# A change to a kernel

A Trainium2 kernel in Tile for eight cores. Each change is traced through the code before it is run; then its result is given, and at the end why.

## The inputs

From the reference program:

~~~python
kernel_name = 'mk_xattn_ffn_d2_seqx_r8_c124a0'
~~~

The reference program's inputs, by name, type and shape, before any split over the cores:

~~~text
x: bfloat16 [16, 128, 256]
ctx_512: bfloat16 [16, 128, 64]
L0_ffn_expert_bias: bfloat16 [8]
L0_ffn_gate_w: bfloat16 [8, 256]
L0_ffn_w1: bfloat16 [8, 128, 256]
L0_ffn_w2: bfloat16 [8, 256, 128]
L0_ffn_w3: bfloat16 [8, 128, 256]
L0_ffn_sw1: bfloat16 [128, 256]
L0_ffn_sw2: bfloat16 [256, 128]
L0_ffn_sw3: bfloat16 [128, 256]
L1_xattn_Wq: bfloat16 [256, 256]
L1_xattn_Wkv_expand: bfloat16 [512, 64]
L1_xattn_Wout: bfloat16 [256, 256]
L1_ffn_w1: bfloat16 [1024, 256]
L1_ffn_w2: bfloat16 [256, 1024]
~~~

## The kernel

This version passes the check below.

~~~python
import concourse.tile as tile
import concourse.bass as bass
from concourse import mybir
A = mybir.AluOpType
AF = mybir.ActivationFunctionType
AX = mybir.AxisListType
F32 = mybir.dt.float32
BF = mybir.dt.bfloat16
F16 = mybir.dt.float16
U32 = mybir.dt.uint32
C8 = ("core_a", "core_b", "hbm")
MAGIC = 12582912.0
NEG = -30000.0
def input_shard_spec():
    return {"x": (C8, None, None), "ctx_512": (C8, None, None)}
def kernel(tc, ins, outs):
    nc = tc.nc
    ins = {k: (v[:, :, :] if len(v.shape) == 3 else v[:, :] if len(v.shape) == 2 else v[:]) for k, v in ins.items()}
    with tc.sbuf_pool(name="sb", bufs=1) as sb, tc.psum_pool(name="ps", bufs=1) as ps:
        def T(shape, dt, name):
            return sb.tile(shape, dt, name=name)
        def P2(dt=F32):
            return ps.tile([128, 1024], F32, name="sc", tag="sc", bufs=2)
        def P1(shape, dt=F32):
            return ps.tile(shape, dt, name="m", tag="m", bufs=4)
        steps = []
        def at(t, fn):
            steps.append((t, len(steps), fn))
        dcopy = nc.vector.tensor_copy
        acopy = nc.scalar.copy
        x = [T([128, 256], BF, f"x{b}") for b in range(2)]
        ct = T([128, 2, 64], BF, "ct")
        gw = T([8, 256], BF, "gw")
        bias = T([128, 8], BF, "bias")
        wkv = T([128, 4, 64], BF, "wkv")
        f1 = T([128, 8, 256], BF, "f1")
        f2 = T([128, 2, 1024], BF, "f2")
        w1T = T([128, 2, 1024], BF, "w1T")
        w3T = T([128, 2, 1024], BF, "w3T")
        swT = T([128, 2, 2, 128], BF, "swT")
        w2T = T([128, 1, 2048], BF, "w2T")
        sw2T = T([128, 1, 256], BF, "sw2T")
        wqT = T([128, 2, 256], BF, "wqT")
        woT = T([128, 2, 256], BF, "woT")
        def loads():
            nc.sync.dma_start(out=x[0][:], in_=ins["x"][0])
            nc.scalar.dma_start(out=ct[:], in_=ins["ctx_512"].rearrange("b t d -> t b d"))
            nc.sync.dma_start(out=x[1][:], in_=ins["x"][1])
            nc.sync.dma_start(out=f1[:], in_=ins["L1_ffn_w1"].rearrange("(b p) d -> p b d", p=128))
            nc.sync.dma_start(out=f2[:], in_=ins["L1_ffn_w2"].rearrange("(b p) d -> p b d", p=128))
            nc.scalar.dma_start(out=gw[:], in_=ins["L0_ffn_gate_w"])
            nc.scalar.dma_start(out=bias[:], in_=ins["L0_ffn_expert_bias"].partition_broadcast(128))
            nc.scalar.dma_start(out=wkv[:], in_=ins["L1_xattn_Wkv_expand"].rearrange("(b p) l -> p b l", p=128))
            nc.sync.dma_start_transpose(out=w1T[:], in_=ins["L0_ffn_w1"].rearrange("e h d -> (e h) d"))
            nc.sync.dma_start_transpose(out=w3T[:], in_=ins["L0_ffn_w3"].rearrange("e h d -> (e h) d"))
            nc.sync.dma_start_transpose(out=swT[:, :, 0, :], in_=ins["L0_ffn_sw1"])
            nc.sync.dma_start_transpose(out=swT[:, :, 1, :], in_=ins["L0_ffn_sw3"])
            nc.sync.dma_start_transpose(out=w2T[:], in_=ins["L0_ffn_w2"].rearrange("e d h -> (e d) h"))
            nc.sync.dma_start_transpose(out=sw2T[:], in_=ins["L0_ffn_sw2"])
            nc.sync.dma_start_transpose(out=wqT[:], in_=ins["L1_xattn_Wq"])
            nc.sync.dma_start_transpose(out=woT[:], in_=ins["L1_xattn_Wout"])
        at(0, loads)
        idf = T([128, 128], F16, "idf")
        idb = T([128, 128], BF, "idb")
        mh = T([128, 1], F32, "mh")
        eps = T([128, 1], F32, "eps")
        wz = T([128, 1], F32, "wz")
        cm = [T([128, 4, 256], BF, f"cm{b}") for b in range(2)]
        v0 = T([128, 2, 8, 9], BF, "v0")
        v1 = T([128, 2, 16, 17], BF, "v1")
        iot = T([128, 8], F32, "iot")
        cb = T([128, 128], BF, "cb")
        def consts():
            nc.vector.memset(eps[:], 1e-5)
            nc.scalar.activation(wz[:], eps[:], AF.Ln)
            nc.scalar.activation(wz[:], wz[:], AF.Exp)
            nc.vector.memset(cm[0][:], 0.0)
            nc.vector.memset(cm[1][:], 0.0)
            nc.vector.memset(v0[:], 1.0)
            nc.gpsimd.memset(idf[:], 0.0)
            nc.gpsimd.affine_select(out=idf[:], in_=idf[:], compare_op=A.not_equal, fill=1.0, base=0, pattern=[[-1, 128]], channel_multiplier=1)
            nc.gpsimd.tensor_copy(idb[:], idf[:])
            nc.gpsimd.memset(mh[:], -0.5)
            nc.gpsimd.memset(cb[:], 0.0)
            nc.gpsimd.affine_select(out=cb[:], in_=cb[:], compare_op=A.is_ge, fill=NEG, base=0, pattern=[[1, 128]], channel_multiplier=-1)
            nc.gpsimd.iota(iot[:], pattern=[[1, 8]], base=0, channel_multiplier=0, allow_small_or_imprecise_dtypes=True)
        at(0.1, consts)
        def ln(b, xin, nm, t, mode):
            st = T([128, 6], F32, f"st{nm}{b}")
            mv = T([128, 2], F32, f"mv{nm}{b}")
            rs = T([128, 1], F32, f"rs{nm}{b}")
            ve = T([128, 1], F32, f"ve{nm}{b}")
            def stats():
                nc.vector.bn_stats(out=st[:], in_=xin)
                nc.vector.bn_aggr(out=mv[:], in_=st[:])
                if mode == "pool":
                    nc.gpsimd.tensor_tensor(out=ve[:], in0=mv[:, 1:2], in1=eps[:], op=A.add)
                    nc.gpsimd.tensor_tensor(out=rs[:], in0=ve[:], in1=mh[:], op=A.pow)
            def root():
                nc.scalar.activation(ve[:], mv[:, 1:2], AF.Ln, bias=eps[:])
                nc.scalar.activation(rs[:], ve[:], AF.Exp, scale=-0.5)
            at(t, stats)
            if mode != "pool":
                at(t + 0.5, root)
            return mv, rs
        def layernorm(b, xin, nm, t, mode):
            mv, rs = ln(b, xin, nm, t, mode)
            xn = T([128, 256], F16, f"xn{nm}{b}")
            at(t + 0.9, lambda: nc.vector.tensor_scalar(out=xn[:], in0=xin, scalar1=mv[:, 0:1], scalar2=rs[:], op0=A.subtract, op1=A.mult))
            return xn
        def transp(b, src, nm, dt, ident, t, eng, n=2, dte=0.3):
            o = T([128, n, 128], dt, f"T{nm}{b}")
            h = {}
            def pe():
                h["p"] = pt = P1([128, n, 128], dt)
                for k in range(n):
                    nc.tensor.transpose(pt[:, k, :], src[:, k * 128:(k + 1) * 128], ident[:])
            at(t, pe)
            at(t + dte, lambda: eng(o[:], h["p"][:]))
            return o
        ctv = ct[:].rearrange("p b (k d) -> p b k d", d=8)
        kT0 = [[T([128, 4, 128], BF, f"kT0{b}{t}") for t in range(2)] for b in range(2)]
        def cprep(b, t0, engs):
            def cmk():
                for g in range(4):
                    nc.gpsimd.tensor_copy(cm[b][:, g, :].rearrange("p (k g d) -> p k g d", g=4, d=8)[:, :, g, :], ctv[:, b])
            at(t0, cmk)
            for t in range(2):
                h = {}
                def pe(t=t, h=h):
                    h["p"] = pt = P1([128, 4, 128], BF)
                    for g in range(4):
                        nc.tensor.transpose(pt[:, g, :], cm[b][:, g, t * 128:(t + 1) * 128], idb[:])
                at(t0 + 0.4 + 0.3 * t, pe)
                at(t0 + 0.7 + 0.3 * t, lambda t=t, h=h: engs[t](kT0[b][t][:], h["p"][:]))
        cprep(0, 2.6, (acopy, acopy))
        cprep(1, 3.5, (dcopy, dcopy))
        def vprep():
            nc.gpsimd.tensor_copy(v0[:, :, :, 0:8], ctv)
            nc.gpsimd.memset(v1[:], 1.0)
        at(3.6, vprep)
        qT = []
        for b in range(2):
            xn = layernorm(b, x[b][:], "a", 2.5 + 0.45 * b, "act")
            qT.append(transp(b, xn, "q", F16, idf, 3.7 + 0.45 * b, dcopy))
        E0 = [[[T([128, 2, 4, 128], F16, f"E0{b}{t}{r}") for r in range(2)] for t in range(2)] for b in range(2)]
        x1 = [T([128, 256], F32, f"x1{b}") for b in range(2)]
        def attn0(b):
            h = {}
            def alloc():
                h["po"] = P1([128, 32, 9])
            def scores(t, rp):
                sc = P2()
                scv = sc[:].rearrange("p (r g q) -> p r g q", r=2, g=4)
                for g in range(4):
                    for r2 in range(2):
                        r = (rp * 2 + r2) * 32
                        nc.tensor.matmul(scv[:, r2, g, :], lhsT=kT0[b][t][r:r + 32, g, :], rhs=qT[b][r:r + 32, t, :], start=True, stop=True)
                nc.scalar.activation(E0[b][t][rp][:], scv, AF.Exp, scale=float(8 ** -0.5))
            def pv(t, rp):
                po = h["po"]
                for r2 in range(2):
                    for g in range(4):
                        kv = t * 4 + rp * 2 + r2
                        nc.tensor.matmul(po[:, kv * 4 + g, :], lhsT=E0[b][t][rp][:, r2, g, :], rhs=v0[:, b, kv, :], start=True, stop=True)
            t0 = 4.4 + 3.6 * b
            at(t0, alloc)
            for i, (t, rp) in enumerate(((0, 0), (0, 1), (1, 0), (1, 1))):
                at(t0 + 0.9 * i, lambda t=t, rp=rp: scores(t, rp))
                at(t0 + 0.9 * i + 1.35, lambda t=t, rp=rp: pv(t, rp))
            rz = T([128, 32], F32, f"rz0{b}")
            o = T([128, 32, 8], F32, f"o0{b}")
            def norm():
                po = h["po"]
                nc.vector.reciprocal(out=rz[:], in_=po[:, :, 8])
                nc.vector.tensor_tensor(out=o[:], in0=po[:, :, 0:8], in1=rz[:].unsqueeze(2).to_broadcast([128, 32, 8]), op=A.mult)
                nc.vector.tensor_tensor(out=x1[b][:], in0=o[:].rearrange("p a d -> p (a d)"), in1=x[b][:], op=A.add)
            at(t0 + 4.2, norm)
        attn0(0)
        attn0(1)
        gT = T([128, 2, 8], BF, "gT")
        bias2 = T([128, 8], F32, "bias2")
        ctT = T([64, 2, 128], BF, "ctT")
        wkvT = T([64, 4, 128], BF, "wkvT")
        pm = T([128, 2], F32, "pm")
        kT1 = T([128, 2, 2, 2, 128], BF, "kT1")
        def gprep():
            ptg = P1([128, 2, 8], BF)
            for k in range(2):
                nc.tensor.transpose(ptg[:, k, :], gw[:, k * 128:(k + 1) * 128], idb[0:8, 0:8])
            dcopy(gT[:], ptg[:])
            nc.vector.tensor_scalar_add(out=bias2[:], in0=bias[:], scalar1=0.5)
            nc.vector.tensor_reduce(out=pm[:], in_=idf[:].rearrange("p (a r c) -> p r a c", r=2, c=16), axis=AX.XY, op=A.add)
        at(5.3, gprep)
        def kv1a():
            ptc = P1([64, 2, 128], BF)
            for b in range(2):
                nc.tensor.transpose(ptc[:, b, :], ct[:, b, :], idb[:])
            dcopy(ctT[:], ptc[:])
            ptw = P1([64, 4, 128], BF)
            for j in range(4):
                nc.tensor.transpose(ptw[:, j, :], wkv[:, j, :], idb[:])
            dcopy(wkvT[:], ptw[:])
        at(5.6, kv1a)
        hk = {}
        def kv1b():
            hk["pk"] = pk = P1([128, 2, 256])
            for t in range(2):
                nc.tensor.matmul(pk[:, t, :], lhsT=wkvT[:, t, :], rhs=ctT[:].rearrange("p b k -> p (b k)"), start=True, stop=True)
            hk["pv"] = pv = P1([128, 2, 256])
            for b in range(2):
                nc.tensor.matmul(pv[:, b, :], lhsT=ctT[:, b, :], rhs=wkvT[:, 2:4, :].rearrange("p j c -> p (j c)"), start=True, stop=True)
        at(6.5, kv1b)
        def kv1c():
            for par in range(2):
                nc.vector.tensor_scalar(out=kT1[:, par].rearrange("p t b k -> p (t b k)"), in0=hk["pk"][:].rearrange("p t k -> p (t k)"), scalar1=pm[:, par:par + 1], scalar2=None, op0=A.mult)
            dcopy(v1[:, :, :, 0:16], hk["pv"][:].rearrange("p b (h d) -> p b h d", d=16))
        at(6.8, kv1c)
        def ternary(w, nblk, ncol, nm, tsum, tcmp, cmp_eng, tsub, dt_cmp):
            asum = T([128, nblk], F32, f"as{nm}")
            s = T([128, nblk], F32, f"s{nm}")
            th = T([128, nblk], F32, f"th{nm}")
            nth = T([128, nblk], F32, f"nth{nm}")
            a = T([128, nblk, ncol], BF, f"ta{nm}")
            c = T([128, nblk, ncol], BF, f"tb{nm}")
            q = T([128, nblk * ncol], BF, f"tq{nm}")
            o = T([128, 16, 128], BF, f"tT{nm}")
            hb = nblk // 2
            for i in range(2):
                at(tsum + 1.1 * i, lambda i=i: nc.vector.tensor_reduce(out=asum[:, i * hb:(i + 1) * hb], in_=w[:, i * hb:(i + 1) * hb], axis=AX.X, op=A.add, apply_absolute_value=True))
            def sc():
                nc.gpsimd.tensor_scalar(out=s[:], in0=asum[:], scalar1=1.0 / ncol, scalar2=1e-5, op0=A.mult, op1=A.max)
                nc.gpsimd.tensor_scalar(out=th[:], in0=s[:], scalar1=0.5, scalar2=None, op0=A.mult)
                nc.gpsimd.tensor_scalar(out=nth[:], in0=s[:], scalar1=-0.5, scalar2=None, op0=A.mult)
            at(tsum + 2.3, sc)
            for j in range(nblk):
                def cmp(j=j):
                    cmp_eng.tensor_scalar(out=a[:, j], in0=w[:, j], scalar1=th[:, j:j + 1], scalar2=s[:, j:j + 1], op0=A.is_gt, op1=A.mult)
                    cmp_eng.tensor_scalar(out=c[:, j], in0=w[:, j], scalar1=nth[:, j:j + 1], scalar2=s[:, j:j + 1], op0=A.is_lt, op1=A.mult)
                at(tcmp + dt_cmp * j, cmp)
            av = a[:].rearrange("p j c -> p (j c)")
            cv = c[:].rearrange("p j c -> p (j c)")
            for i in range(4):
                at(tsub + 1.0 * i, lambda i=i: nc.gpsimd.tensor_tensor(out=q[:, i * 512:(i + 1) * 512], in0=av[:, i * 512:(i + 1) * 512], in1=cv[:, i * 512:(i + 1) * 512], op=A.subtract))
            at(tsub + 4.2, lambda: nc.sync.dma_start_transpose(out=o[:], in_=q[:]))
            return o
        w1q = ternary(f1, 8, 256, "w1", 5.2, 8.0, nc.gpsimd, 14.0, 0.7)
        w2q = ternary(f2, 2, 1024, "w2", 7.4, 10.2, nc.gpsimd, 20.0, 1.8)
        w1qv = w1q[:].rearrange("p (j k) c -> p k j c", k=2)
        w2qv = w2q[:].rearrange("p (j k) c -> p k j c", k=8)
        x2 = [T([128, 256], F32, f"x2{b}") for b in range(2)]
        moe_t = (11.4, 15.2)
        def moe(b):
            tb = moe_t[b]
            xn = layernorm(b, x1[b][:], "b", tb - 2.0, ("act", "pool")[b])
            xT2 = transp(b, xn, "m", F16, idf, tb - 0.7, (acopy, dcopy)[b])
            h = {}
            th = T([128, 8], F32, f"gth{b}")
            bz = T([128, 8], F32, f"bz{b}")
            s = T([128, 8], F32, f"gs{b}")
            m8 = T([128, 8], F32, f"m8{b}")
            i8 = T([128, 8], U32, f"i8{b}")
            i8f = T([128, 8], F32, f"i8f{b}")
            s0 = T([128, 8], F32, f"s0{b}")
            s1 = T([128, 8], F32, f"s1{b}")
            sm = T([128, 8], F32, f"sm{b}")
            def gate():
                lg = P1([128, 8])
                for k in range(2):
                    nc.tensor.matmul(lg[:], lhsT=xT2[:, k, :], rhs=gT[:, k, :], start=(k == 0), stop=(k == 1))
                if b == 0:
                    nc.scalar.activation(th[:], lg[:], AF.Exp, scale=-1.0)
                    nc.vector.tensor_scalar_add(out=th[:], in0=th[:], scalar1=1.0)
                    nc.vector.reciprocal(out=s[:], in_=th[:])
                else:
                    nc.scalar.activation(th[:], lg[:], AF.Tanh, scale=0.5)
                    nc.vector.tensor_scalar(out=s[:], in0=th[:], scalar1=0.5, scalar2=0.5, op0=A.mult, op1=A.add)
                nc.vector.tensor_tensor(out=bz[:], in0=s[:], in1=bias[:], op=A.add)
                nc.vector.max(out=m8[:], in_=bz[:])
                nc.vector.max_index(out=i8[:], in_max=m8[:], in_values=bz[:])
                dcopy(i8f[:], i8[:])
                nc.vector.scalar_tensor_tensor(out=s0[:], in0=iot[:], scalar=i8f[:, 0:1], in1=s[:], op0=A.is_equal, op1=A.mult)
                nc.vector.scalar_tensor_tensor(out=s1[:], in0=iot[:], scalar=i8f[:, 1:2], in1=s[:], op0=A.is_equal, op1=A.mult)
                nc.vector.tensor_add(out=sm[:], in0=s0[:], in1=s1[:])
            at(tb, gate)
            sil = T([128, 9, 128], BF, f"sil{b}")
            z = T([128, 9, 128], BF, f"z{b}")
            zT = T([128, 9, 128], BF, f"zT{b}")
            def up(hf):
                h[hf] = sc = P2()
                h13 = sc[:].rearrange("p (j c) -> p j c", j=2)
                for j, wT in ((0, w1T), (1, w3T)):
                    for k in range(2):
                        nc.tensor.matmul(h13[:, j, :], lhsT=xT2[:, k, :], rhs=wT[:, k, hf * 512:(hf + 1) * 512], start=(k == 0), stop=(k == 1))
            def act(hf):
                h13 = h[hf][:].rearrange("p (j c) -> p j c", j=2)
                for e4 in range(4):
                    e = hf * 4 + e4
                    nc.scalar.activation(sil[:, e, :], h13[:, 0, e4 * 128:(e4 + 1) * 128], AF.Silu, scale=sm[:, e:e + 1])
                    nc.vector.scalar_tensor_tensor(out=z[:, e, :], in0=h13[:, 1, e4 * 128:(e4 + 1) * 128], scalar=sm[:, e:e + 1], in1=sil[:, e, :], op0=A.mult, op1=A.mult)
            def shared():
                h["s"] = ph = P1([128, 256])
                for k in range(2):
                    nc.tensor.matmul(ph[:], lhsT=xT2[:, k, :], rhs=swT[:, k].rearrange("p j c -> p (j c)"), start=(k == 0), stop=(k == 1))
            def shact():
                ph = h["s"]
                nc.scalar.activation(sil[:, 8, :], ph[:, 0:128], AF.Silu)
                nc.vector.tensor_tensor(out=z[:, 8, :], in0=ph[:, 128:256], in1=sil[:, 8, :], op=A.mult)
            def ztr(lo, hi):
                h[lo, hi] = pt = P1([128, hi - lo, 128], BF)
                for e in range(lo, hi):
                    nc.tensor.transpose(pt[:, e - lo, :], z[:, e, :], idb[:])
            def zev(lo, hi, eng):
                eng(zT[:, lo:hi, :], h[lo, hi][:])
            def down(lo, hi):
                if lo == 0:
                    h["y"] = P1([128, 256])
                py = h["y"]
                for e in range(lo, hi):
                    rhs = w2T[:, 0, e * 256:(e + 1) * 256] if e < 8 else sw2T[:, 0, :]
                    nc.tensor.matmul(py[:], lhsT=zT[:, e, :], rhs=rhs, start=(e == 0), stop=(e == 8))
            at(tb + 0.1, lambda: up(0))
            at(tb + 1.6, lambda: act(0))
            at(tb + 0.2, lambda: shared())
            at(tb + 0.3, lambda: up(1))
            at(tb + 2.6, shact)
            at(tb + 2.7, lambda: act(1))
            at(tb + 2.9, lambda: ztr(0, 4))
            at(tb + 3.2, lambda: zev(0, 4, dcopy))
            at(tb + 3.9, lambda: ztr(4, 9))
            at(tb + 4.2, lambda: zev(4, 9, dcopy))
            at(tb + 4.0, lambda: down(0, 4))
            at(tb + 4.5, lambda: down(4, 9))
            at(tb + 6.0, lambda: nc.vector.tensor_tensor(out=x2[b][:], in0=h["y"][:], in1=x1[b][:], op=A.add))
        moe(0)
        moe(1)
        x3 = [T([128, 256], F32, f"x3{b}") for b in range(2)]
        cb4 = cb[:].unsqueeze(1).to_broadcast([128, 4, 128])
        l1_t = (19.6, 23.4)
        def attn1(b):
            tb = l1_t[b]
            xn = layernorm(b, x2[b][:], "c", tb - 2.0, "pool")
            xT3 = transp(b, xn, "l", F16, idf, tb - 0.7, dcopy)
            h = {}
            q1 = T([128, 2, 128], BF, f"q1{b}")
            E1 = [T([128, 2, 2, 2, 128], BF, f"E1{b}{r}") for r in range(2)]
            def qproj():
                h["q"] = pq = P1([128, 2, 128])
                for t in range(2):
                    for k in range(2):
                        nc.tensor.matmul(pq[:, t, :], lhsT=wqT[:, k, t * 128:(t + 1) * 128], rhs=xT3[:, k, :], start=(k == 0), stop=(k == 1))
            at(tb, qproj)
            at(tb + 0.4, lambda: dcopy(q1[:], h["q"][:]))
            def mask(rp):
                h[rp] = sc = P2()
                for r2 in range(2):
                    nc.tensor.matmul(sc[:, r2 * 512:(r2 + 1) * 512].rearrange("p (a q) -> p a q", a=4), lhsT=idb[:], rhs=cb4, start=True, stop=False)
            def scores(rp):
                scv = h[rp][:].rearrange("p (r t j q) -> p r t j q", r=2, t=2, j=2)
                for t in range(2):
                    for j in range(2):
                        for r2 in range(2):
                            r = (rp * 2 + r2) * 32
                            nc.tensor.matmul(scv[:, r2, t, j, :], lhsT=kT1[r:r + 32, j, t, b, :], rhs=q1[r:r + 32, t, :], start=False, stop=(t == 1 and j == 1))
                nc.scalar.activation(E1[rp][:], scv, AF.Exp, scale=0.25)
            def pv(rp):
                if rp == 0:
                    h["po"] = P1([128, 16, 17])
                po = h["po"]
                for r2 in range(2):
                    for t in range(2):
                        for j in range(2):
                            hd = t * 8 + (rp * 2 + r2) * 2 + j
                            nc.tensor.matmul(po[:, hd, :], lhsT=E1[rp][:, r2, t, j, :], rhs=v1[:, b, hd, :], start=True, stop=True)
            at(tb - 1.5, lambda: mask(0))
            at(tb - 0.65, lambda: mask(1))
            at(tb + 0.9, lambda: scores(0))
            at(tb + 1.3, lambda: scores(1))
            at(tb + 2.2, lambda: pv(0))
            at(tb + 3.0, lambda: pv(1))
            rz = T([128, 16], F32, f"rz1{b}")
            o = T([128, 16, 16], BF, f"o1{b}")
            def norm():
                po = h["po"]
                nc.vector.reciprocal(out=rz[:], in_=po[:, :, 16])
                nc.vector.tensor_tensor(out=o[:], in0=po[:, :, 0:16], in1=rz[:].unsqueeze(2).to_broadcast([128, 16, 16]), op=A.mult)
            at(tb + 3.4, norm)
            oT = transp(b, o[:].rearrange("p a d -> p (a d)"), "o", BF, idb, tb + 4.2, dcopy)
            def wout():
                h["w"] = pw = P1([128, 256])
                for k in range(2):
                    nc.tensor.matmul(pw[:], lhsT=oT[:, k, :], rhs=woT[:, k, :], start=(k == 0), stop=(k == 1))
            at(tb + 4.8, wout)
            at(tb + 5.4, lambda: nc.vector.tensor_tensor(out=x3[b][:], in0=h["w"][:], in1=x2[b][:], op=A.add))
        attn1(0)
        attn1(1)
        mine = [T([128, 256], BF, f"mine{b}") for b in range(2)]
        every = [T([128, 8, 256], BF, f"every{b}") for b in range(2)]
        ff_t = (27.8, 31.6)
        SH = 1536.0
        def ffn(b):
            tb = ff_t[b]
            mv, rs = ln(b, x3[b][:], "d", tb - 2.7, "pool")
            xc = T([128, 256], F32, f"xc{b}")
            mx = T([128, 1], F32, f"mx{b}")
            am = T([128, 1], F32, f"am{b}")
            ra = T([128, 1], F32, f"ra{b}")
            qs = T([128, 1], F32, f"qs{b}")
            stok = T([128, 1], F32, f"stok{b}")
            xi = T([128, 256], F16, f"xi{b}")
            def q1():
                nc.vector.tensor_scalar(out=xc[:], in0=x3[b][:], scalar1=mv[:, 0:1], scalar2=None, op0=A.subtract)
                nc.vector.tensor_reduce(out=mx[:], in_=xc[:], axis=AX.X, op=A.max, apply_absolute_value=True)
                nc.vector.tensor_scalar(out=am[:], in0=mx[:], scalar1=rs[:], scalar2=1e-5, op0=A.mult, op1=A.max)
                nc.vector.reciprocal(out=ra[:], in_=am[:])
                nc.vector.tensor_scalar(out=qs[:], in0=ra[:], scalar1=rs[:], scalar2=127.0, op0=A.mult, op1=A.mult)
                nc.vector.tensor_scalar(out=xi[:], in0=xc[:], scalar1=qs[:], scalar2=SH, op0=A.mult, op1=A.add)
                nc.vector.tensor_scalar(out=stok[:], in0=am[:], scalar1=1.0 / 127.0, scalar2=None, op0=A.mult)
            at(tb - 2.0, q1)
            def unshift(o, i):
                nc.vector.tensor_scalar(out=o, in0=i, scalar1=SH, scalar2=127.0, op0=A.subtract, op1=A.min)
            xiT = transp(b, xi, "f", F16, idf, tb - 0.6, unshift)
            h = {}
            def up():
                h["h"] = sc = P2()
                for c in range(2):
                    for k in range(2):
                        nc.tensor.matmul(sc[:, c * 512:(c + 1) * 512].rearrange("p (j c) -> p j c", j=4), lhsT=xiT[:, k, :], rhs=w1qv[:, k, c * 4:(c + 1) * 4, :], start=(k == 0), stop=(k == 1))
            at(tb, up)
            g = T([128, 2, 512], F32, f"g{b}")
            mg = T([128, 2], F32, f"mg{b}")
            def gelu():
                for c in range(2):
                    nc.scalar.activation(g[:, c], h["h"][:, c * 512:(c + 1) * 512], AF.Gelu_apprx_tanh, scale=stok[:])
                    nc.vector.tensor_reduce(out=mg[:, c:c + 1], in_=g[:, c], axis=AX.X, op=A.max, apply_absolute_value=True)
            at(tb + 1.0, gelu)
            am2 = T([128, 1], F32, f"am2{b}")
            ra2 = T([128, 1], F32, f"ra2{b}")
            q2 = T([128, 1], F32, f"q2{b}")
            st2 = T([128, 1], F32, f"st2{b}")
            gi = T([128, 2, 512], F16, f"gi{b}")
            def quant():
                nc.vector.tensor_scalar(out=am2[:], in0=mg[:, 0:1], scalar1=mg[:, 1:2], scalar2=1e-5, op0=A.max, op1=A.max)
                nc.vector.reciprocal(out=ra2[:], in_=am2[:])
                nc.vector.tensor_scalar(out=q2[:], in0=ra2[:], scalar1=127.0, scalar2=None, op0=A.mult)
                nc.vector.tensor_scalar(out=gi[:, 0], in0=g[:, 0], scalar1=q2[:], scalar2=SH, op0=A.mult, op1=A.add)
                nc.vector.tensor_scalar(out=gi[:, 1], in0=g[:, 1], scalar1=q2[:], scalar2=SH, op0=A.mult, op1=A.add)
                nc.vector.tensor_scalar(out=st2[:], in0=am2[:], scalar1=1.0 / 127.0, scalar2=None, op0=A.mult)
            at(tb + 2.8, quant)
            giT = []
            for c in range(2):
                giT.append(transp(f"{b}{c}", gi[:, c, :], "g", F16, idf, tb + 3.9 + 0.35 * c, unshift, n=4))
            def down(c):
                if c == 0:
                    h["y"] = P1([128, 256])
                py = h["y"]
                for k in range(4):
                    nc.tensor.matmul(py[:].rearrange("p (j c) -> p j c", j=2), lhsT=giT[c][:, k, :], rhs=w2qv[:, c * 4 + k], start=(c + k == 0), stop=(c == 1 and k == 3))
            at(tb + 4.6, lambda: down(0))
            at(tb + 5.2, lambda: down(1))
            at(tb + 6.2, lambda: nc.vector.scalar_tensor_tensor(out=mine[b][:], in0=h["y"][:], scalar=st2[:], in1=x3[b][:], op0=A.mult, op1=A.add))
        ffn(0)
        ffn(1)
        ET = mybir.EngineType
        with tc.manual_schedule(engines={ET.PE, ET.Activation, ET.DVE, ET.Pool, ET.SP}):
            for _, _, fn in sorted(steps, key=lambda s: s[:2]):
                fn()
            with tc.collective(replica_groups=[list(range(8))], shared_outs=[every[0][:], every[1][:]], sems=2) as cc:
                incs = [cc.remote_dma_broadcast_einops(every[b][:], mine[b][:], remote_sem=cc.sems[b], repeat="R p f -> S p R f") for b in range(2)]
                for b in range(2):
                    cc.wait_inc(cc.sems[b], incs[b], acquire=[every[b][:]])
            ov = outs[0].rearrange("(r b) t d -> b t r d", b=2)
            for b in range(2):
                nc.sync.dma_start(out=ov[b], in_=every[b][:])
~~~

## The check

Each version is built for the chip and then run in the instruction-level simulator with its race detector on. The run must end, and the outputs must be finite and agree with the reference within bounds. A version can fail by a data race, a semaphore race, a deadlock, NaN or inf, wrong values, a read of memory that it has not written, or a refusal by the build. The simulator fills memory that was never written with NaN and refuses most reads of bytes that still belong to an earlier tile. Tile gives a tile its slot at its first write; tiles of one tag take their slots in the order in which the code first writes them, while other ready work may be reordered; a deadlock over slots is found when the kernel is built. The race detector takes semaphore waits and drains, with what follows from them, as order. Queue order serves between TensorE's matmuls and transposes, except in the row-tile case below; on another engine it does not order a compute instruction's write after an earlier compute instruction's read, whatever the distance. It also counts as data races, when nothing orders them, two engines on one PSUM bank and 32-partition quadrant, reads included; two matmuls from different row tiles of one tiling mode into one bank and quadrant; and two Pool instructions in which different Q7 cores both read or both write the same 16 partitions, the cores being counted from each operand's start partition. A wait on an engine's compute instruction covers its earlier compute instructions. Most reads of SBUF or PSUM bytes last written under another tensor's name are refused, padding included.

## Change 1, to the kernel above

~~~diff
--- before.py
+++ after.py
@@ -19,10 +19,13 @@
     with tc.sbuf_pool(name="sb", bufs=1) as sb, tc.psum_pool(name="ps", bufs=1) as ps:
         def T(shape, dt, name):
             return sb.tile(shape, dt, name=name)
-        def P2(dt=F32):
-            return ps.tile([128, 1024], F32, name="sc", tag="sc", bufs=2)
+        def PA():
+            return ps.tile([128, 512], F32, name="pa", tag="pa", bufs=4)
+        def PO(shape):
+            return ps.tile(shape, F32, name="po", tag="po", bufs=2)
         def P1(shape, dt=F32):
-            return ps.tile(shape, dt, name="m", tag="m", bufs=4)
+            return ps.tile(shape, dt, name="m", tag="m", bufs=2)
+        SH = 1536.0
         steps = []
         def at(t, fn):
             steps.append((t, len(steps), fn))
@@ -72,8 +75,7 @@
         cb = T([128, 128], BF, "cb")
         def consts():
             nc.vector.memset(eps[:], 1e-5)
-            nc.scalar.activation(wz[:], eps[:], AF.Ln)
-            nc.scalar.activation(wz[:], wz[:], AF.Exp)
+            nc.scalar.activation(wz[:], eps[:], AF.Exp)
             nc.vector.memset(cm[0][:], 0.0)
             nc.vector.memset(cm[1][:], 0.0)
             nc.vector.memset(v0[:], 1.0)
@@ -85,7 +87,7 @@
             nc.gpsimd.affine_select(out=cb[:], in_=cb[:], compare_op=A.is_ge, fill=NEG, base=0, pattern=[[1, 128]], channel_multiplier=-1)
             nc.gpsimd.iota(iot[:], pattern=[[1, 8]], base=0, channel_multiplier=0, allow_small_or_imprecise_dtypes=True)
         at(0.1, consts)
-        def ln(b, xin, nm, t, mode):
+        def ln(b, xin, nm, t):
             st = T([128, 6], F32, f"st{nm}{b}")
             mv = T([128, 2], F32, f"mv{nm}{b}")
             rs = T([128, 1], F32, f"rs{nm}{b}")
@@ -93,20 +95,14 @@
             def stats():
                 nc.vector.bn_stats(out=st[:], in_=xin)
                 nc.vector.bn_aggr(out=mv[:], in_=st[:])
-                if mode == "pool":
-                    nc.gpsimd.tensor_tensor(out=ve[:], in0=mv[:, 1:2], in1=eps[:], op=A.add)
-                    nc.gpsimd.tensor_tensor(out=rs[:], in0=ve[:], in1=mh[:], op=A.pow)
-            def root():
-                nc.scalar.activation(ve[:], mv[:, 1:2], AF.Ln, bias=eps[:])
-                nc.scalar.activation(rs[:], ve[:], AF.Exp, scale=-0.5)
+                nc.gpsimd.tensor_tensor(out=ve[:], in0=mv[:, 1:2], in1=eps[:], op=A.add)
+                nc.gpsimd.tensor_tensor(out=rs[:], in0=ve[:], in1=mh[:], op=A.pow)
             at(t, stats)
-            if mode != "pool":
-                at(t + 0.5, root)
             return mv, rs
-        def layernorm(b, xin, nm, t, mode):
-            mv, rs = ln(b, xin, nm, t, mode)
+        def layernorm(b, xin, nm, t):
+            mv, rs = ln(b, xin, nm, t)
             xn = T([128, 256], F16, f"xn{nm}{b}")
-            at(t + 0.9, lambda: nc.vector.tensor_scalar(out=xn[:], in0=xin, scalar1=mv[:, 0:1], scalar2=rs[:], op0=A.subtract, op1=A.mult))
+            at(t + 1.0, lambda: nc.vector.tensor_scalar(out=xn[:], in0=xin, scalar1=mv[:, 0:1], scalar2=rs[:], op0=A.subtract, op1=A.mult))
             return xn
         def transp(b, src, nm, dt, ident, t, eng, n=2, dte=0.3):
             o = T([128, n, 128], dt, f"T{nm}{b}")
@@ -141,33 +137,34 @@
         at(3.6, vprep)
         qT = []
         for b in range(2):
-            xn = layernorm(b, x[b][:], "a", 2.5 + 0.45 * b, "act")
+            xn = layernorm(b, x[b][:], "a", 2.3 + 0.45 * b)
             qT.append(transp(b, xn, "q", F16, idf, 3.7 + 0.45 * b, dcopy))
-        E0 = [[[T([128, 2, 4, 128], F16, f"E0{b}{t}{r}") for r in range(2)] for t in range(2)] for b in range(2)]
+        E0 = [[[T([128, 4, 128], F16, f"E0{b}{t}{r}") for r in range(4)] for t in range(2)] for b in range(2)]
         x1 = [T([128, 256], F32, f"x1{b}") for b in range(2)]
+        l0_t = (4.6, 8.6)
         def attn0(b):
             h = {}
             def alloc():
-                h["po"] = P1([128, 32, 9])
+                h["po"] = PO([128, 32, 9])
             def scores(t, rp):
-                sc = P2()
-                scv = sc[:].rearrange("p (r g q) -> p r g q", r=2, g=4)
+                sc = [PA() for _ in range(2)]
                 for g in range(4):
                     for r2 in range(2):
                         r = (rp * 2 + r2) * 32
-                        nc.tensor.matmul(scv[:, r2, g, :], lhsT=kT0[b][t][r:r + 32, g, :], rhs=qT[b][r:r + 32, t, :], start=True, stop=True)
-                nc.scalar.activation(E0[b][t][rp][:], scv, AF.Exp, scale=float(8 ** -0.5))
-            def pv(t, rp):
+                        nc.tensor.matmul(sc[r2][:, g * 128:(g + 1) * 128], lhsT=kT0[b][t][r:r + 32, g, :], rhs=qT[b][r:r + 32, t, :], start=True, stop=True)
+                for r2 in range(2):
+                    nc.scalar.activation(E0[b][t][rp * 2 + r2][:].rearrange("p g q -> p (g q)"), sc[r2][:], AF.Exp, scale=float(8 ** -0.5))
+            def pv(t, r):
                 po = h["po"]
-                for r2 in range(2):
-                    for g in range(4):
-                        kv = t * 4 + rp * 2 + r2
-                        nc.tensor.matmul(po[:, kv * 4 + g, :], lhsT=E0[b][t][rp][:, r2, g, :], rhs=v0[:, b, kv, :], start=True, stop=True)
-            t0 = 4.4 + 3.6 * b
+                kv = t * 4 + r
+                for g in range(4):
+                    nc.tensor.matmul(po[:, kv * 4 + g, :], lhsT=E0[b][t][r][:, g, :], rhs=v0[:, b, kv, :], start=True, stop=True)
+            t0 = l0_t[b]
             at(t0, alloc)
             for i, (t, rp) in enumerate(((0, 0), (0, 1), (1, 0), (1, 1))):
-                at(t0 + 0.9 * i, lambda t=t, rp=rp: scores(t, rp))
-                at(t0 + 0.9 * i + 1.35, lambda t=t, rp=rp: pv(t, rp))
+                at(t0 + 0.96 * i, lambda t=t, rp=rp: scores(t, rp))
+                at(t0 + 0.96 * i + 1.4, lambda t=t, rp=rp: pv(t, rp * 2))
+                at(t0 + 0.96 * i + 1.8, lambda t=t, rp=rp: pv(t, rp * 2 + 1))
             rz = T([128, 32], F32, f"rz0{b}")
             o = T([128, 32, 8], F32, f"o0{b}")
             def norm():
@@ -175,7 +172,7 @@
                 nc.vector.reciprocal(out=rz[:], in_=po[:, :, 8])
                 nc.vector.tensor_tensor(out=o[:], in0=po[:, :, 0:8], in1=rz[:].unsqueeze(2).to_broadcast([128, 32, 8]), op=A.mult)
                 nc.vector.tensor_tensor(out=x1[b][:], in0=o[:].rearrange("p a d -> p (a d)"), in1=x[b][:], op=A.add)
-            at(t0 + 4.2, norm)
+            at(t0 + 5.0, norm)
         attn0(0)
         attn0(1)
         gT = T([128, 2, 8], BF, "gT")
@@ -216,191 +213,172 @@
                 nc.vector.tensor_scalar(out=kT1[:, par].rearrange("p t b k -> p (t b k)"), in0=hk["pk"][:].rearrange("p t k -> p (t k)"), scalar1=pm[:, par:par + 1], scalar2=None, op0=A.mult)
             dcopy(v1[:, :, :, 0:16], hk["pv"][:].rearrange("p b (h d) -> p b h d", d=16))
         at(6.8, kv1c)
-        def ternary(w, nblk, ncol, nm, tsum, tcmp, cmp_eng, tsub, dt_cmp):
+        def ternary(w, nblk, ncol, nm, t0, dt):
             asum = T([128, nblk], F32, f"as{nm}")
             s = T([128, nblk], F32, f"s{nm}")
-            th = T([128, nblk], F32, f"th{nm}")
-            nth = T([128, nblk], F32, f"nth{nm}")
-            a = T([128, nblk, ncol], BF, f"ta{nm}")
-            c = T([128, nblk, ncol], BF, f"tb{nm}")
-            q = T([128, nblk * ncol], BF, f"tq{nm}")
+            r = T([128, nblk], F32, f"r{nm}")
+            a = T([128, nblk, ncol], F16, f"ta{nm}")
+            q = T([128, nblk, ncol], BF, f"tq{nm}")
             o = T([128, 16, 128], BF, f"tT{nm}")
             hb = nblk // 2
             for i in range(2):
-                at(tsum + 1.1 * i, lambda i=i: nc.vector.tensor_reduce(out=asum[:, i * hb:(i + 1) * hb], in_=w[:, i * hb:(i + 1) * hb], axis=AX.X, op=A.add, apply_absolute_value=True))
+                at(t0[0] + 1.15 * i, lambda i=i: nc.vector.tensor_reduce(out=asum[:, i * hb:(i + 1) * hb], in_=w[:, i * hb:(i + 1) * hb], axis=AX.X, op=A.add, apply_absolute_value=True))
             def sc():
-                nc.gpsimd.tensor_scalar(out=s[:], in0=asum[:], scalar1=1.0 / ncol, scalar2=1e-5, op0=A.mult, op1=A.max)
-                nc.gpsimd.tensor_scalar(out=th[:], in0=s[:], scalar1=0.5, scalar2=None, op0=A.mult)
-                nc.gpsimd.tensor_scalar(out=nth[:], in0=s[:], scalar1=-0.5, scalar2=None, op0=A.mult)
-            at(tsum + 2.3, sc)
+                nc.vector.tensor_scalar(out=s[:], in0=asum[:], scalar1=1.0 / ncol, scalar2=1e-5, op0=A.mult, op1=A.max)
+                nc.vector.reciprocal(out=r[:], in_=s[:])
+            at(t0[0] + 2.3, sc)
             for j in range(nblk):
-                def cmp(j=j):
-                    cmp_eng.tensor_scalar(out=a[:, j], in0=w[:, j], scalar1=th[:, j:j + 1], scalar2=s[:, j:j + 1], op0=A.is_gt, op1=A.mult)
-                    cmp_eng.tensor_scalar(out=c[:, j], in0=w[:, j], scalar1=nth[:, j:j + 1], scalar2=s[:, j:j + 1], op0=A.is_lt, op1=A.mult)
-                at(tcmp + dt_cmp * j, cmp)
-            av = a[:].rearrange("p j c -> p (j c)")
-            cv = c[:].rearrange("p j c -> p (j c)")
-            for i in range(4):
-                at(tsub + 1.0 * i, lambda i=i: nc.gpsimd.tensor_tensor(out=q[:, i * 512:(i + 1) * 512], in0=av[:, i * 512:(i + 1) * 512], in1=cv[:, i * 512:(i + 1) * 512], op=A.subtract))
-            at(tsub + 4.2, lambda: nc.sync.dma_start_transpose(out=o[:], in_=q[:]))
+                at(t0[1] + dt * j, lambda j=j: nc.vector.tensor_scalar(out=a[:, j], in0=w[:, j], scalar1=r[:, j:j + 1], scalar2=SH, op0=A.mult, op1=A.add))
+            for i in range(2):
+                at(t0[2] + 0.35 * i, lambda i=i: nc.vector.tensor_scalar(out=a[:, i * hb:(i + 1) * hb], in0=a[:, i * hb:(i + 1) * hb], scalar1=SH - 1.0, scalar2=SH + 1.0, op0=A.max, op1=A.min))
+            for j in range(nblk):
+                at(t0[3] + dt * j, lambda j=j: nc.vector.tensor_scalar(out=q[:, j], in0=a[:, j], scalar1=SH, scalar2=s[:, j:j + 1], op0=A.subtract, op1=A.mult))
+            at(t0[3] + dt * nblk, lambda: nc.sync.dma_start_transpose(out=o[:], in_=q[:].rearrange("p j c -> p (j c)")))
             return o
-        w1q = ternary(f1, 8, 256, "w1", 5.2, 8.0, nc.gpsimd, 14.0, 0.7)
-        w2q = ternary(f2, 2, 1024, "w2", 7.4, 10.2, nc.gpsimd, 20.0, 1.8)
+        w1q = ternary(f1, 8, 256, "w1", (5.2, 7.6, 9.8, 11.6), 0.2)
+        w2q = ternary(f2, 2, 1024, "w2", (14.0, 17.0, 18.0, 18.8), 0.4)
         w1qv = w1q[:].rearrange("p (j k) c -> p k j c", k=2)
         w2qv = w2q[:].rearrange("p (j k) c -> p k j c", k=8)
         x2 = [T([128, 256], F32, f"x2{b}") for b in range(2)]
-        moe_t = (11.4, 15.2)
+        moe_t = (12.4, 16.4)
         def moe(b):
             tb = moe_t[b]
-            xn = layernorm(b, x1[b][:], "b", tb - 2.0, ("act", "pool")[b])
-            xT2 = transp(b, xn, "m", F16, idf, tb - 0.7, (acopy, dcopy)[b])
+            xn = layernorm(b, x1[b][:], "b", tb - 2.0)
+            xT2 = transp(b, xn, "m", F16, idf, tb - 0.6, dcopy)
             h = {}
             th = T([128, 8], F32, f"gth{b}")
             bz = T([128, 8], F32, f"bz{b}")
             s = T([128, 8], F32, f"gs{b}")
             m8 = T([128, 8], F32, f"m8{b}")
-            i8 = T([128, 8], U32, f"i8{b}")
-            i8f = T([128, 8], F32, f"i8f{b}")
-            s0 = T([128, 8], F32, f"s0{b}")
-            s1 = T([128, 8], F32, f"s1{b}")
+            mt = T([128, 8], F32, f"mt{b}")
+            br = T([128, 8], F32, f"br{b}")
             sm = T([128, 8], F32, f"sm{b}")
+            at(4.0, lambda: nc.gpsimd.memset(mt[:], -3.0e38))
             def gate():
                 lg = P1([128, 8])
                 for k in range(2):
                     nc.tensor.matmul(lg[:], lhsT=xT2[:, k, :], rhs=gT[:, k, :], start=(k == 0), stop=(k == 1))
-                if b == 0:
-                    nc.scalar.activation(th[:], lg[:], AF.Exp, scale=-1.0)
-                    nc.vector.tensor_scalar_add(out=th[:], in0=th[:], scalar1=1.0)
-                    nc.vector.reciprocal(out=s[:], in_=th[:])
-                else:
-                    nc.scalar.activation(th[:], lg[:], AF.Tanh, scale=0.5)
-                    nc.vector.tensor_scalar(out=s[:], in0=th[:], scalar1=0.5, scalar2=0.5, op0=A.mult, op1=A.add)
+                nc.scalar.activation(th[:], lg[:], AF.Tanh, scale=0.5)
+            at(tb, gate)
+            def top2():
+                nc.vector.tensor_scalar(out=s[:], in0=th[:], scalar1=0.5, scalar2=0.5, op0=A.mult, op1=A.add)
                 nc.vector.tensor_tensor(out=bz[:], in0=s[:], in1=bias[:], op=A.add)
                 nc.vector.max(out=m8[:], in_=bz[:])
-                nc.vector.max_index(out=i8[:], in_max=m8[:], in_values=bz[:])
-                dcopy(i8f[:], i8[:])
-                nc.vector.scalar_tensor_tensor(out=s0[:], in0=iot[:], scalar=i8f[:, 0:1], in1=s[:], op0=A.is_equal, op1=A.mult)
-                nc.vector.scalar_tensor_tensor(out=s1[:], in0=iot[:], scalar=i8f[:, 1:2], in1=s[:], op0=A.is_equal, op1=A.mult)
-                nc.vector.tensor_add(out=sm[:], in0=s0[:], in1=s1[:])
-            at(tb, gate)
-            sil = T([128, 9, 128], BF, f"sil{b}")
+                dcopy(mt[:, 0:2], m8[:, 0:2])
+                nc.vector.match_replace(out=br[:], in_to_replace=mt[:], in_values=bz[:], imm_value=-1.0e30)
+                nc.vector.scalar_tensor_tensor(out=sm[:], in0=br[:], scalar=-1.0e29, in1=s[:], op0=A.is_lt, op1=A.mult)
+            at(tb + 0.5, top2)
+            sil = [T([128, 128], BF, f"sil{b}{e}") for e in range(9)]
             z = T([128, 9, 128], BF, f"z{b}")
             zT = T([128, 9, 128], BF, f"zT{b}")
-            def up(hf):
-                h[hf] = sc = P2()
-                h13 = sc[:].rearrange("p (j c) -> p j c", j=2)
-                for j, wT in ((0, w1T), (1, w3T)):
-                    for k in range(2):
-                        nc.tensor.matmul(h13[:, j, :], lhsT=xT2[:, k, :], rhs=wT[:, k, hf * 512:(hf + 1) * 512], start=(k == 0), stop=(k == 1))
-            def act(hf):
-                h13 = h[hf][:].rearrange("p (j c) -> p j c", j=2)
-                for e4 in range(4):
-                    e = hf * 4 + e4
-                    nc.scalar.activation(sil[:, e, :], h13[:, 0, e4 * 128:(e4 + 1) * 128], AF.Silu, scale=sm[:, e:e + 1])
-                    nc.vector.scalar_tensor_tensor(out=z[:, e, :], in0=h13[:, 1, e4 * 128:(e4 + 1) * 128], scalar=sm[:, e:e + 1], in1=sil[:, e, :], op0=A.mult, op1=A.mult)
+            def up(j, hf):
+                h[j, hf] = hp = PA()
+                wT = (w1T, w3T)[j]
+                for k in range(2):
+                    nc.tensor.matmul(hp[:], lhsT=xT2[:, k, :], rhs=wT[:, k, hf * 512:(hf + 1) * 512], start=(k == 0), stop=(k == 1))
+            def silu(e):
+                nc.scalar.activation(sil[e][:], h[0, e // 4][:, e % 4 * 128:(e % 4 + 1) * 128], AF.Silu, scale=sm[:, e:e + 1])
+            def gatemul(e):
+                nc.vector.scalar_tensor_tensor(out=z[:, e, :], in0=h[1, e // 4][:, e % 4 * 128:(e % 4 + 1) * 128], scalar=sm[:, e:e + 1], in1=sil[e][:], op0=A.mult, op1=A.mult)
             def shared():
                 h["s"] = ph = P1([128, 256])
                 for k in range(2):
                     nc.tensor.matmul(ph[:], lhsT=xT2[:, k, :], rhs=swT[:, k].rearrange("p j c -> p (j c)"), start=(k == 0), stop=(k == 1))
-            def shact():
-                ph = h["s"]
-                nc.scalar.activation(sil[:, 8, :], ph[:, 0:128], AF.Silu)
-                nc.vector.tensor_tensor(out=z[:, 8, :], in0=ph[:, 128:256], in1=sil[:, 8, :], op=A.mult)
             def ztr(lo, hi):
-                h[lo, hi] = pt = P1([128, hi - lo, 128], BF)
+                h["z", lo] = pt = P1([128, hi - lo, 128], BF)
                 for e in range(lo, hi):
                     nc.tensor.transpose(pt[:, e - lo, :], z[:, e, :], idb[:])
-            def zev(lo, hi, eng):
-                eng(zT[:, lo:hi, :], h[lo, hi][:])
             def down(lo, hi):
                 if lo == 0:
-                    h["y"] = P1([128, 256])
+                    h["y"] = PO([128, 256])
                 py = h["y"]
                 for e in range(lo, hi):
                     rhs = w2T[:, 0, e * 256:(e + 1) * 256] if e < 8 else sw2T[:, 0, :]
                     nc.tensor.matmul(py[:], lhsT=zT[:, e, :], rhs=rhs, start=(e == 0), stop=(e == 8))
-            at(tb + 0.1, lambda: up(0))
-            at(tb + 1.6, lambda: act(0))
-            at(tb + 0.2, lambda: shared())
-            at(tb + 0.3, lambda: up(1))
-            at(tb + 2.6, shact)
-            at(tb + 2.7, lambda: act(1))
-            at(tb + 2.9, lambda: ztr(0, 4))
-            at(tb + 3.2, lambda: zev(0, 4, dcopy))
-            at(tb + 3.9, lambda: ztr(4, 9))
-            at(tb + 4.2, lambda: zev(4, 9, dcopy))
-            at(tb + 4.0, lambda: down(0, 4))
-            at(tb + 4.5, lambda: down(4, 9))
-            at(tb + 6.0, lambda: nc.vector.tensor_tensor(out=x2[b][:], in0=h["y"][:], in1=x1[b][:], op=A.add))
+            at(tb + 0.05, lambda: up(0, 0))
+            at(tb + 0.9, lambda: up(1, 0))
+            at(tb + 1.8, lambda: up(0, 1))
+            at(tb + 2.7, lambda: up(1, 1))
+            at(tb + 3.0, shared)
+            for e in range(8):
+                at(tb + 1.8 + 0.25 * e, lambda e=e: silu(e))
+                at(tb + 2.2 + 0.25 * e, lambda e=e: gatemul(e))
+            at(tb + 3.9, lambda: nc.scalar.activation(sil[8][:], h["s"][:, 0:128], AF.Silu))
+            at(tb + 4.3, lambda: nc.vector.tensor_tensor(out=z[:, 8, :], in0=h["s"][:, 128:256], in1=sil[8][:], op=A.mult))
+            at(tb + 3.3, lambda: ztr(0, 4))
+            at(tb + 3.7, lambda: dcopy(zT[:, 0:4, :], h["z", 0][:]))
+            at(tb + 4.4, lambda: down(0, 4))
+            at(tb + 4.5, lambda: ztr(4, 9))
+            at(tb + 4.9, lambda: dcopy(zT[:, 4:9, :], h["z", 4][:]))
+            at(tb + 5.3, lambda: down(4, 9))
+            at(tb + 6.5, lambda: nc.vector.tensor_tensor(out=x2[b][:], in0=h["y"][:], in1=x1[b][:], op=A.add))
         moe(0)
         moe(1)
         x3 = [T([128, 256], F32, f"x3{b}") for b in range(2)]
         cb4 = cb[:].unsqueeze(1).to_broadcast([128, 4, 128])
-        l1_t = (19.6, 23.4)
+        l1_t = (21.0, 25.0)
         def attn1(b):
             tb = l1_t[b]
-            xn = layernorm(b, x2[b][:], "c", tb - 2.0, "pool")
-            xT3 = transp(b, xn, "l", F16, idf, tb - 0.7, dcopy)
+            xn = layernorm(b, x2[b][:], "c", tb - 2.0)
+            xT3 = transp(b, xn, "l", F16, idf, tb - 0.6, dcopy)
             h = {}
             q1 = T([128, 2, 128], BF, f"q1{b}")
-            E1 = [T([128, 2, 2, 2, 128], BF, f"E1{b}{r}") for r in range(2)]
+            E1 = [T([128, 2, 2, 128], BF, f"E1{b}{r}") for r in range(4)]
             def qproj():
                 h["q"] = pq = P1([128, 2, 128])
                 for t in range(2):
                     for k in range(2):
                         nc.tensor.matmul(pq[:, t, :], lhsT=wqT[:, k, t * 128:(t + 1) * 128], rhs=xT3[:, k, :], start=(k == 0), stop=(k == 1))
             at(tb, qproj)
-            at(tb + 0.4, lambda: dcopy(q1[:], h["q"][:]))
-            def mask(rp):
-                h[rp] = sc = P2()
-                for r2 in range(2):
-                    nc.tensor.matmul(sc[:, r2 * 512:(r2 + 1) * 512].rearrange("p (a q) -> p a q", a=4), lhsT=idb[:], rhs=cb4, start=True, stop=False)
+            at(tb + 0.5, lambda: dcopy(q1[:], h["q"][:]))
+            def mask(r):
+                h[r] = sc = PA()
+                nc.tensor.matmul(sc[:].rearrange("p (a q) -> p a q", a=4), lhsT=idb[:], rhs=cb4, start=True, stop=False)
             def scores(rp):
-                scv = h[rp][:].rearrange("p (r t j q) -> p r t j q", r=2, t=2, j=2)
                 for t in range(2):
                     for j in range(2):
                         for r2 in range(2):
                             r = (rp * 2 + r2) * 32
-                            nc.tensor.matmul(scv[:, r2, t, j, :], lhsT=kT1[r:r + 32, j, t, b, :], rhs=q1[r:r + 32, t, :], start=False, stop=(t == 1 and j == 1))
-                nc.scalar.activation(E1[rp][:], scv, AF.Exp, scale=0.25)
-            def pv(rp):
-                if rp == 0:
-                    h["po"] = P1([128, 16, 17])
+                            scv = h[rp * 2 + r2][:].rearrange("p (t j q) -> p t j q", t=2, j=2)
+                            nc.tensor.matmul(scv[:, t, j, :], lhsT=kT1[r:r + 32, j, t, b, :], rhs=q1[r:r + 32, t, :], start=False, stop=(t == 1 and j == 1))
+            def ex(r):
+                nc.scalar.activation(E1[r][:].rearrange("p t j q -> p (t j q)"), h[r][:], AF.Exp, scale=0.25)
+            def pv(r):
+                if r == 0:
+                    h["po"] = PO([128, 16, 17])
                 po = h["po"]
-                for r2 in range(2):
-                    for t in range(2):
-                        for j in range(2):
-                            hd = t * 8 + (rp * 2 + r2) * 2 + j
-                            nc.tensor.matmul(po[:, hd, :], lhsT=E1[rp][:, r2, t, j, :], rhs=v1[:, b, hd, :], start=True, stop=True)
-            at(tb - 1.5, lambda: mask(0))
-            at(tb - 0.65, lambda: mask(1))
-            at(tb + 0.9, lambda: scores(0))
+                for t in range(2):
+                    for j in range(2):
+                        hd = t * 8 + r * 2 + j
+                        nc.tensor.matmul(po[:, hd, :], lhsT=E1[r][:, t, j, :], rhs=v1[:, b, hd, :], start=True, stop=True)
+            for r in range(4):
+                at(tb - 1.0 + 0.1 * r, lambda r=r: mask(r))
+                at(tb + 1.5 + 0.48 * r, lambda r=r: ex(r))
+                at(tb + 2.1 + 0.48 * r, lambda r=r: pv(r))
+            at(tb + 1.0, lambda: scores(0))
             at(tb + 1.3, lambda: scores(1))
-            at(tb + 2.2, lambda: pv(0))
-            at(tb + 3.0, lambda: pv(1))
             rz = T([128, 16], F32, f"rz1{b}")
             o = T([128, 16, 16], BF, f"o1{b}")
             def norm():
                 po = h["po"]
                 nc.vector.reciprocal(out=rz[:], in_=po[:, :, 16])
                 nc.vector.tensor_tensor(out=o[:], in0=po[:, :, 0:16], in1=rz[:].unsqueeze(2).to_broadcast([128, 16, 16]), op=A.mult)
-            at(tb + 3.4, norm)
-            oT = transp(b, o[:].rearrange("p a d -> p (a d)"), "o", BF, idb, tb + 4.2, dcopy)
+            at(tb + 3.8, norm)
+            oT = transp(b, o[:].rearrange("p a d -> p (a d)"), "o", BF, idb, tb + 4.5, dcopy, dte=0.4)
             def wout():
                 h["w"] = pw = P1([128, 256])
                 for k in range(2):
                     nc.tensor.matmul(pw[:], lhsT=oT[:, k, :], rhs=woT[:, k, :], start=(k == 0), stop=(k == 1))
-            at(tb + 4.8, wout)
-            at(tb + 5.4, lambda: nc.vector.tensor_tensor(out=x3[b][:], in0=h["w"][:], in1=x2[b][:], op=A.add))
+            at(tb + 5.2, wout)
+            at(tb + 5.7, lambda: nc.vector.tensor_tensor(out=x3[b][:], in0=h["w"][:], in1=x2[b][:], op=A.add))
         attn1(0)
         attn1(1)
         mine = [T([128, 256], BF, f"mine{b}") for b in range(2)]
         every = [T([128, 8, 256], BF, f"every{b}") for b in range(2)]
-        ff_t = (27.8, 31.6)
-        SH = 1536.0
+        ff_t = (29.0, 33.0)
         def ffn(b):
             tb = ff_t[b]
-            mv, rs = ln(b, x3[b][:], "d", tb - 2.7, "pool")
+            mv, rs = ln(b, x3[b][:], "d", tb - 2.6)
             xc = T([128, 256], F32, f"xc{b}")
             mx = T([128, 1], F32, f"mx{b}")
             am = T([128, 1], F32, f"am{b}")
@@ -422,16 +400,16 @@
             xiT = transp(b, xi, "f", F16, idf, tb - 0.6, unshift)
             h = {}
             def up():
-                h["h"] = sc = P2()
                 for c in range(2):
+                    h[c] = sc = PA()
                     for k in range(2):
-                        nc.tensor.matmul(sc[:, c * 512:(c + 1) * 512].rearrange("p (j c) -> p j c", j=4), lhsT=xiT[:, k, :], rhs=w1qv[:, k, c * 4:(c + 1) * 4, :], start=(k == 0), stop=(k == 1))
+                        nc.tensor.matmul(sc[:].rearrange("p (j c) -> p j c", j=4), lhsT=xiT[:, k, :], rhs=w1qv[:, k, c * 4:(c + 1) * 4, :], start=(k == 0), stop=(k == 1))
             at(tb, up)
             g = T([128, 2, 512], F32, f"g{b}")
             mg = T([128, 2], F32, f"mg{b}")
             def gelu():
                 for c in range(2):
-                    nc.scalar.activation(g[:, c], h["h"][:, c * 512:(c + 1) * 512], AF.Gelu_apprx_tanh, scale=stok[:])
+                    nc.scalar.activation(g[:, c], h[c][:], AF.Gelu_apprx_tanh, scale=stok[:])
                     nc.vector.tensor_reduce(out=mg[:, c:c + 1], in_=g[:, c], axis=AX.X, op=A.max, apply_absolute_value=True)
             at(tb + 1.0, gelu)
             am2 = T([128, 1], F32, f"am2{b}")
@@ -452,7 +430,7 @@
                 giT.append(transp(f"{b}{c}", gi[:, c, :], "g", F16, idf, tb + 3.9 + 0.35 * c, unshift, n=4))
             def down(c):
                 if c == 0:
-                    h["y"] = P1([128, 256])
+                    h["y"] = PO([128, 256])
                 py = h["y"]
                 for k in range(4):
                     nc.tensor.matmul(py[:].rearrange("p (j c) -> p j c", j=2), lhsT=giT[c][:, k, :], rhs=w2qv[:, c * 4 + k], start=(c + k == 0), stop=(c == 1 and k == 3))
~~~

### Trace

1. The diff, in order.
 - `P2` (two tiles of two banks) gives way to `PA` (tag "pa", 4 bufs, one bank) and `PO` (tag "po", 2 bufs). `P1` (tag "m") goes from 4 bufs to 2. `SH` moves up.
 - `consts`: the Ln warm-up goes; `wz` now comes straight from Exp of `eps`.
 - `ln`: only the Pool path stays; `xn` moves to t+1.0.
 - `attn0`: each score tile has one bank, E0 is split four ways, `po` goes to tag "po", times change.
 - `ternary`: compare and subtract become fp16 rounding with 1536 on DVE.
 - `moe`: `max_index` becomes `match_replace`; `up` is split into four PA tiles; `sil` has one tile per expert; new times.
 - `attn1`: four PA masks, four `ex`, `po` on tag "po".
 - `ffn`: PA tiles for `up`, PO for `down`.

2. PSUM space: "pa" 4 banks + "po" 2 + "m" 2 = 8. The largest tiles are `[128, 512]` fp32 at 2048 bytes, `[128, 32, 9]` at 1152 bytes, `[128, 16, 17]` at 1088 bytes, and `[128, 2, 256]` fp32 in "m" at 2048 bytes. Each is one bank, so eight banks hold all of them.

3. Is the new top-2 sound? `mt` is filled with -3.0e38 by Pool before its two DVE columns are written from `m8[:, 0:2]`. The other six entries match no value of `bz`. `br` becomes -1.0e30 at two places, and `is_lt` -1.0e29 times `s` gives `sm`. The values agree with the former one-hot sum, and every byte is written first.

4. Is the new ternary sound? `a` = w·r + 1536 in fp16, where the spacing from 1024 to 2048 is 1, so the write rounds to an integer. The clamp to 1535..1537 works in place over the same elements. Subtracting 1536 and multiplying by `s` gives -s, 0 or s. An exact half rounds to 1536, the even neighbour, as the strict compare did. The finding is closed by `scalar1=SH - 1.0, scalar2=SH + 1.0`.

5. Row tiles in `attn0`: `sc[r2]` gives each of the two concurrent row groups its own tile and hence its own bank. A later pair in the same bank must wait for the Exp that frees the tile. Closed by `sc = [PA() for _ in range(2)]`.

6. Slots of "pa", with 4 bufs. attn0 writes and reads two per call. moe(0) takes four at 12.45, 13.3, 14.2 and 15.1. moe(1) starts at 16.45 on the slot of (0,0), whose last Silu is at 14.95. attn1 masks at 20.0 to 20.3 need moe(1)'s four. The last of them needs `gatemul(7)` at 16.4+2.2+1.75 = 20.35 on DVE, which rests on PE work issued before 20.3. No cycle arises here.

7. Slots of "po": attn0's two (norms at 9.6 and 13.6), moe downs at 16.8 and 20.8, attn1 from 23.1. moe(0)'s sum is at 18.9 and moe(1)'s at 22.9. Each reader is issued before the second-next first write.

8. Slots of "m", now 2, early part. PE first writes: 3.0, 3.3, 3.7, 3.9, 4.15, 4.2; reads at 3.3, 3.6, 4.0, 4.2, 4.45, 4.5. At most a write at 4.2 waits for a DVE read at 4.2 whose own input was written at 3.9, so this moves on. `gprep`, `kv1a` and `kv1b` read each pair before the next pair.

9. Middle part, tb = 12.4 and 16.4. First writes of "m" on PE:
 - 15.4 `shared` of moe(0), call it S; last read at `tb + 4.3` = 16.7 by DVE (`sil[8]` product).
 - 15.7 `ztr(0, 4)`, call it Z; read by DVE at `tb + 3.7` = 16.1.
 - 15.8 the transpose of `xnb1` in moe(1), call it X (`tb - 0.6`); read by DVE at `tb - 0.6 + 0.3`, also nominally 16.1.
 Both slots hold S and Z when X asks for one. X can be written only after S or Z is released.

10. Can DVE release one before it needs X? S is released by a DVE instruction at 16.7, after X's copy at 16.1 on the same queue. So if X takes S's slot, DVE stands at X's copy, X waits for S, and S waits for DVE: a cycle.

11. Could Z's slot serve instead? That depends on the two steps near 16.1, and `sorted(steps, key=lambda s: s[:2])` compares floats. 12.4 + 3.7 rounds to about 16.1000000000000014. 16.4 - 0.6 is about 15.7999999999999989, and adding 0.3, on a grid of 3.55e-15, gives about 16.0999999999999979. So X's copy sorts before Z's copy. DVE meets `dcopy` of X first, while Z's release lies behind it. The cycle holds for Z's slot as well as S's.

12. Could DVE run Z's copy early? The steps run inside `tc.manual_schedule(engines={ET.PE, ET.Activation, ET.DVE, ET.Pool, ET.SP})`, which names DVE and PE; its body is not printed, but the hand-sorted times mean that the listed engines keep the written order. The Trainium skill states VectorE's queue is strict FIFO, so at run time it cannot pass the blocked copy either. With the former four bufs, X had a spare slot.

13. The remaining place: moe(1) has S' at 19.4 (read to 20.7) and Z' at 19.7 (read 20.1), then attn1's transpose at 20.4. Z' is read before that, so its slot can serve there.

14. Weighing: arithmetic, space, operand rules and the other tags close. The deciding place is the third "m" tile at 15.8 with two bufs, where both holders are released by DVE instructions queued behind the copy of the tile that waits. That is independent of timing and would be met while the build assigns slots, before any run. The forecast is a deadlock over slots; the residual doubt is whether the scheduler may lift Z's copy ahead.

Verdict before the run: it deadlocks (chance of passing: 10 in 100).

### Result

The version deadlocked.

~~~text
concourse.bass_interp.DeadlockException: Deadlock detected!
Tile m_670 (needed by I-671, InstMatmult from kernel.py::113) is waiting for a slot of tag 'm' (without tag= or offset=, a tile's tag is its name) of pool 'ps' (bufs=2); all of that tag's slots are held by m_659, m_664.
If the tiles on a line above must be live at the same time, raise bufs= for their tag or give some of them another tag.
Core 0, ins I-672, InstMatmult from kernel.py::113 deadlocked waiting for instruction I-671, InstMatmult from kernel.py::113 to start in instruction I-672
Core 0, ins I-675, InstTensorCopy from kernel.py::115 deadlocked waiting for instruction I-672, InstMatmult from kernel.py::113 to complete in instruction I-675
Core 0, ins I-675, InstTensorCopy from kernel.py::115 deadlocked waiting for instruction I-671, InstMatmult from kernel.py::113 to complete in instruction I-675
Core 0, ins I-676, InstTensorScalarPtr from kernel.py::282 deadlocked waiting for instruction I-675, InstTensorCopy from kernel.py::115 to start in instruction I-676
Core 0, ins I-677, InstTensorCopy from kernel.py::309 deadlocked waiting for instruction I-676, InstTensorScalarPtr from kernel.py::282 to start in instruction I-677
Core 0, ins I-678, InstTensorScalarPtr from kernel.py::227 deadlocked waiting for instruction I-677, InstTensorCopy from kernel.py::309 to start in instruction I-678
Core 0, ins I-679, InstReciprocal from kernel.py::228 deadlocked waiting for instruction I-678, InstTensorScalarPtr from kernel.py::227 to complete in instruction I-679
Core 0, ins I-681, InstTensorScalarPtr from kernel.py::282 deadlocked waiting for instruction I-676, InstTensorScalarPtr from kernel.py::282 to start in instruction I-681
Core 0, ins I-681, InstTensorScalarPtr from kernel.py::282 deadlocked waiting for instruction I-679, InstReciprocal from kernel.py::228 to start in instruction I-681
Core 0, ins I-683, InstMatmult from kernel.py::260 deadlocked waiting
~~~

## Trying a fix

Steps 9 to 11 found it: m_659 is S, m_664 is Z, m_670 is X; X's copy I-675 precedes Z's copy I-677. S needs a "po" slot. Separately, `ffn` reads `x3` at 26.4 and 30.4, before its writes at 26.7 and 30.7, so `ln` moves later.

~~~diff
--- before.py
+++ after.py
@@ -282,5 +282,5 @@
                 nc.vector.scalar_tensor_tensor(out=z[:, e, :], in0=h[1, e // 4][:, e % 4 * 128:(e % 4 + 1) * 128], scalar=sm[:, e:e + 1], in1=sil[e][:], op0=A.mult, op1=A.mult)
             def shared():
-                h["s"] = ph = P1([128, 256])
+                h["s"] = ph = PO([128, 256])
                 for k in range(2):
                     nc.tensor.matmul(ph[:], lhsT=xT2[:, k, :], rhs=swT[:, k].rearrange("p j c -> p (j c)"), start=(k == 0), stop=(k == 1))
@@ -379,5 +379,5 @@
         def ffn(b):
             tb = ff_t[b]
-            mv, rs = ln(b, x3[b][:], "d", tb - 2.6)
+            mv, rs = ln(b, x3[b][:], "d", tb - 2.2)
             xc = T([128, 256], F32, f"xc{b}")
             mx = T([128, 1], F32, f"mx{b}")
~~~

Z and X then fill the two "m" slots. S lives in "po" from 15.4 to 16.7, after the norm at 13.6; S' lives from 19.4 to 20.7, after the sum at 18.9, so two slots suffice and PSUM stays at eight banks. The statistics at 26.8 and 30.8 follow both `x3` writes and precede `q1`. The mask at 20.3 waits only for the product at 20.35. Doubt remains over values from the new rounding and `match_replace`. Chance of passing: 85 in 100.

The patched version passed the check.

The run confirms that the two hunks together pass in the simulator; the patched version was not run on a chip. The patch cures the slot cycle. While `shared` lives it takes one of the two `PO` slots, both of which were free at that time. Another place, not run, is `ztr`'s first copy at `tb + 3.65`, ahead of the transpose's copy. The `ln` hunk was not tested alone, so the `x3` fault rests on the code.

## Why change 1 failed

The rule comes from the message: a tile waits until one of its tag's slots is released. When every holder's release is queued behind an instruction that needs the waiting tile, none of them comes. Here both releases, Z's copy and the `sil[8]` product of S, stand on DVE behind X's copy. The diff cut `P1` to `bufs=2` while `shared`, `ztr` and moe(1)'s transpose overlap. Before the change `P1` had `bufs=4`, so a third tile did not have to wait for these two.

On a chip. The build stops while the instructions are being ordered, so no program exists and nothing reaches a chip.

The trace in hindsight. Steps 9 to 11 decided it, and the message confirms their chain. The trace did not list `gatemul(6)`, also nominally 16.1 (12.4 + 2.2 + 1.5), which is the `InstTensorScalarPtr` between the two copies.

Step 8 is false in "`gprep`, `kv1a` and `kv1b` read each pair": `kv1b` only writes `pk` and `pv`, and `kv1c` reads them at 6.8. `gprep` has one `m` tile, not a pair. The conclusion for that stretch stands.

Step 12 rested on the unprinted body of `tc.manual_schedule`. The result settles its doubt, and step 14's: `ztr`'s copy was not lifted ahead.

The trace also did not compare the new times across the end of `attn1` and the start of `ffn`. In this code a reader has to be called after its writer. The first kernel wrote `x3[0]` at 19.6 + 5.4 = 25.0 and took its statistics at 27.8 - 2.7 = 25.1. The change put them at 26.7 and 26.4, the wrong way round, and did the same for `x3[1]`. The patched version takes the statistics at 26.8 and 30.8. The build stopped at the slots, so no run showed this fault by itself.

To carry over. When a change lowers `bufs` of a shared tag under a hand-ordered schedule, list the tiles live at each first write and check that some holder's release does not wait, by queue order or by data, for an instruction that needs the waiting tile. Where two nominal times tie, compute the floating-point sums that the sort compares. Where stage times move, also check that each reader still sorts after its writer.
